# A change to a kernel

A Trainium2 kernel in raw Bass. Each change is traced through the code before it is run; then its result is given, and at the end why.

## The inputs

From the reference program:

~~~python
kernel_name = 'mk_flamingo_gated_d2_seqx_r8_c0b0f7'
~~~

The reference program's inputs, by name, type and shape:

~~~text
x: float32 [64, 64, 256]
ctx_512: float32 [64, 64, 64]
g_xattn: float32 [2]
g_ffn: float32 [2]
L0_ffn_gate_w: float32 [64, 256]
L0_ffn_gu_w: float32 [64, 128, 256]
L0_ffn_dp_w: float32 [64, 256, 64]
L0_ffn_sh_gate_w: float32 [64, 256]
L0_ffn_sh_up_w: float32 [64, 256]
L0_ffn_sh_down_w: float32 [256, 64]
L0_ffn_sh_gate1_w: float32 [1, 256]
L1_xattn_Wc: float32 [256, 256]
L1_xattn_bc: float32 [256]
L1_ffn_w_fc: float32 [1024, 256]
L1_ffn_w_proj: float32 [256, 1024]
~~~

## The kernel

This version passes the check below. Parts that the changes do not touch are left out, as marked.

~~~python
import numpy as np
import concourse.bass as bass
from concourse import mybir
ALU = mybir.AluOpType
ACT = mybir.ActivationFunctionType
AX = mybir.AxisListType
F32 = mybir.dt.float32
F16 = mybir.dt.float16
BF16 = mybir.dt.bfloat16
I32 = mybir.dt.int32
RMAX = bass.bass_isa.ReduceOp.max
P = 128
B, S, H = 64, 64, 256
C = 64
NT = B * S // P
G = 4
E, I = 64, 64
NPAIR = E // 2
CH = 512
NCH = B * S // CH
# ... lines 21 to 31 left out
HALF = (14, 18)
HT = HALF[0]
HX = max(HALF)
FROM = (0, HT, NT)
GT = 4
TILES = tuple(-(-(8 * n + E - 1) // GT) * GT for n in HALF)
TMAX = max(TILES)
NG = TILES[0] // GT
NGG = sum(TILES) // GT
# ... lines 41 to 45 left out
EPS = 1e-5
# ... lines 47 to 57 left out
NXG = 4
# ... lines 59 to 63 left out
def const_columns():
    at, out = 0, {}
    for name, width in (("ident", P), ("ones0", 8), ("ones1", 4), ("part0", 2), ("part1", 1)):
        out[name] = (at, width)
        at += width
    return out, at
def attention_table():
# ... lines 71 to 77 left out
    for layer, (nk, d) in enumerate(LAYERS):
        put(f"ones{layer}", np.arange(nk)[None, :] % 2 == (r >= S))
        rp = 2 * P // nk
        put(f"part{layer}", (r % 64 // rp == np.arange(64 // rp)[None, :]) * (r % rp < 2 * d))
    return t
def route_columns():
    at, out = 0, {}
    for name, width in (("tri", P), ("ones", P), ("ident", P), ("eid", E), ("base", E), ("upto", E), ("below", E), ("part", E)):
        out[name] = (at, width)
        at += width
    return out, at
def route_table():
# ... lines 90 to 102 left out
    put("part", (r == np.arange(E)[None, :]) / P)
    return t
def tile_columns():
    at, out = 0, {}
    for name, width in (("tix", TMAX), ("t128", TMAX), ("thr", HX), ("ebase", 1)):
        out[name] = (at, at + width)
        at += width
    return out, at
# ... lines 111 to 121 left out
def own_table():
    r, out = np.arange(P)[:, None], []
    for nk, d in LAYERS:
        out.append(np.repeat(-1.0 * (r % (2 * P // nk) - 2 * d == np.arange(2)[None, :]), S, axis=1))
# ... lines 126 to 132 left out
def inside(t):
    return not known(t) or 0 <= t < NT
def past(t, n):
    return not known(t) or t >= n
def sweep(eng, step, last, lead=4):
# ... lines 138 to 142 left out
    for t in range(NT - 4, last + 1):
# ... lines 144 to 157 left out
def flamingo_block(nc, x_in, ctx, ctxT, gates, consts, wpairs, wsmall, wshdown, wc_in, bc_in, wfc_in, wproj_in, out):
    sb = lambda name, shape, dt=F32: nc.alloc_sbuf_tensor(name, shape, dt)
# ... lines 160 to 166 left out
    KDS = sb("KDS", [P, 2 * NKD, 2 * S])
# ... lines 168 to 171 left out
    epsilon = sb("epsilon", [P, 1])
# ... lines 173 to 175 left out
    mv = sb("mv", [P, 4, 2])
    mvr, ver, rsr = sb("mvr", [P, NT, 2]), sb("ver", [P, NT, 1]), sb("rsr", [P, NT, 1])
    ve = sb("ve", [P, 4, 1])
# ... lines 179 to 198 left out
    XG = [carve([G, P]) for _ in range(NXG)]
    Q1 = [carve([G, P], F16) for _ in range(2)]
    Q2 = [carve([G, P]) for _ in range(2)]
    K16 = [carve([2, 4 * S], F16) for _ in range(2)]
# ... lines 203 to 265 left out
    W8X = ver[:, 0:8 * (HALF[1] - 16), :].rearrange("p (t k) a -> p t (k a)", k=8)
# ... lines 267 to 297 left out
    bank8 = nc.alloc_psum_tensor("bank", [P, 8 * 512], F32)
    bank = [bank8[:, n * 512:(n + 1) * 512] for n in range(8)]
# ... lines 300 to 325 left out
    d_x, d_kd, d_ctx = ([sem(f"{n}{part}") for part in range(parts)] for n, parts in (("d_x", 3), ("d_kd", 2), ("d_ctx", 3)))
    PARTS = ((0, 8), (8, 24), (24, B))
    d_wf, ve2, rs2 = sem("d_wf"), sem("ve2"), sem("rs2")
# ... lines 329 to 333 left out
    lnames = ("stats", "mv", "ve", "rs", "out")
    LNA = {n: sem("ln_" + n) for n in lnames}
    LND = {n: sem("lnd_" + n) for n in ("stats", "mv", "out")}
    names = ("t1_ready", "q_ready", "vd_set", "vd_ready", "k16_ready", "mx_ready", "mx_done", "t2_ready", "q2_ready",
# ... lines 338 to 341 left out
    STAT_BASE = [0, NT, 2 * NT, 0]
    LNS = [LNA, LNA, LNA, LND]
    xv = x_in.rearrange("(n p) h -> p n h", p=P)
    ov = out.rearrange("(n p) h -> p n h", p=P)
    def gu_view(t, at):
        return RW[:, bass.ds(2 * t, 2), at:at + KT * P].rearrange("p e (m i) -> p e m i", i=I)
    def tile_x(t):
        return x[:, bass.ds(t, 1), :].rearrange("p a h -> p (a h)") if not known(t) else x[:, t, :]
    def attention_shape(layer):
        nk, d = LAYERS[layer]
        return nk, d, nk // 2, C + nk, G * nk * S // 512, nk // 4
    def value_blocks(layer, j, half):
        nk, d = LAYERS[layer]
        return VD[j][half * S:(half + 1) * S].rearrange("p b (n h w) -> p b n h w", h=2, w=P // nk)[:, :, :, half, 0:d]
    def value_rows(layer, t, half):
        d = LAYERS[layer][1]
        return V[half * S:(half + 1) * S, bass.ds(t * 2, 2), :].rearrange("p b (n r) -> p b n r", r=2 * d)[:, :, :, half * d:(half + 1) * d]
# ... lines 359 to 362 left out
    TABLE_DONE = 4 * NHALF + 11
    TOP = ("top", "negated", "replaced", "mask", "sum")
    INNER_STEPS = ("gate", "product", "low", "gain")
    PLACE = ("weighted", "position", "first8", "index")
    def top_at(step, t):
        return len(TOP) * t + TOP.index(step) + 1
    def inner_at(step, t):
        return len(INNER_STEPS) * t + INNER_STEPS.index(step) + 1
    def place_at(step, t):
        return len(PLACE) * t + PLACE.index(step) + 1
    mnames = ("xd", "gu", "sl", "in", "ih", "ih2", "il", "dn", "ye", "ya", "ix", "key", "key8", "wt8", "wt", "cb", "w8")
    M = {n: sem("m_" + n) for n in mnames}
    fnames = ("mxt", "mxr", "mxs", "tp_ready", "xf_ready", "am_done", "amx", "ams", "abs_ready", "c_done", "sx_ready", "u_done", "x8_ready",
              "wam", "was", "wabs", "wc_done", "wu_done", "w8_ready", "hm_done",
              "hr", "fs", "h_ready", "r_ready", "hs_ready", "hc_done", "hu_done", "h8_ready", "y_ready", "y_done")
    F = {n: sem("f_" + n) for n in fnames}
    with nc.Block() as block:
        def kd_done(t, q, layer):
            nk = LAYERS[layer][0]
            each = 16 * nk // NKD
            before = 0 if layer == 0 else 16 * LAYERS[0][0] * NT // NKD
            return before + each * (t + NKD - q) if known(t) else t * each + (before + each * (NKD - q))
        FILLS = 16 * NHALF * (NPAIR - 1)
        IX_DONE = NHALF + NT + 1
        ADDS = 8
        BIAS_FROM, BIAS_DONE = 8, 19
        def group_at(g):
            return int(g >= NG), (g - NG if g >= NG else g) * GT
        def half_of(t):
            return int(t >= HT)
# ... lines 393 to 398 stand in the diff
            sp.dma_start(x[:, 0:4, :], xv[:, 0:4, :]).then_inc(d_x[0], 16)
            for n, g in enumerate(gates):
                sp.dma_start(gate[:, 2 * n:2 * n + 2], g.rearrange("(a d) -> a d", a=1).to_broadcast([P, 2])).then_inc(d_small, 16)
            def own_rows(layer):
                nk, d = LAYERS[layer]
                a = CW + RCW + TCW + layer * 2 * S
                rp = 2 * P // nk
                for n in range(nk // 2):
                    at = slice(n * rp + 2 * d, n * rp + 2 * d + 2)
                    sp.dma_start(KDS[at], consts[at, a:a + 2 * S].unsqueeze(1).to_broadcast([2, 2 * NKD, 2 * S])).then_inc(d_own, 16)
            def keys(g, layer, first=0, last=None):
                nk, d = LAYERS[layer]
                if g >= 2:
                    sp.wait_ge(A[layer]["sc_ready"], 4 * (g - 1) * nk // 2)
                for k in range(first, last or nk):
                    at = k // 2 * (2 * P // nk) + k % 2 * d
                    sp.dma_start(KDS[at:at + d, g % 2 * 8:g % 2 * 8 + 8, k % 2 * S:(k % 2 + 1) * S],
                                 ctxT[k * d:(k + 1) * d, 8 * g * S:8 * (g + 1) * S].rearrange("c (b s) -> c b s", b=8)).then_inc(d_kd[g % 2], 16)
            def values(part, halves=(0, 1)):
                b0, b1 = PARTS[part]
                for half in halves:
                    sp.dma_start(V[half * S:(half + 1) * S, b0:b1, :], ctx[b0:b1].rearrange("b t c -> t b c")).then_inc(d_ctx[part], 16)
            sp.wait_ge(kd_zero, 1)
            own_rows(0)
            keys(0, 0)
            values(0)
            def pair(n, dst, done):
                sp.dma_start(dst[0].rearrange("p m e i -> p (m e i)"), wpairs[:, bass.ds(n, 1), 0:KT * 2 * P].rearrange("p a w -> p (a w)")).then_inc(done, 16)
                for half in range(2):
                    sp.dma_start(dst[1][half * I:(half + 1) * I], wpairs[:, bass.ds(n, 1), KT * 2 * P:PW].rearrange("(e i) a w -> i e (a w)", e=2)).then_inc(done, 16)
# ... lines 429 to 434 left out
            def pads(n):
                e0, e1 = E * n // (NPAIR - 2), E * (n + 1) // (NPAIR - 2)
                for h in range(NHALF):
                    pad = xs[h][0:E * RS, :].rearrange("(e r) w -> r e w", r=RS)[0:P]
                    sp.dma_start(pad[:, e0:e1, :], ZERO.unsqueeze(1).to_broadcast([P, e1 - e0, XW])).then_inc(d_fill, 16)
                    if n == 0:
                        sp.dma_start(xs[h][E * RS:E * RS + P, :], ZERO).then_inc(d_fill, 16)
            for n in range(2, NPAIR):
# ... lines 443 to 449 left out
                if n in (2, 3):
                    at = slice(12 + 10 * (n - 2), 22 + 10 * (n - 2))
                    sp.dma_start(x[:, at, :], xv[:, at, :]).then_inc(d_x[2], 16)
# ... lines 453 to 499 left out
                        keys(t, 1)
                    sp.dma_start(bc, bc_in.rearrange("(a d) -> a d", a=1)).then_inc(d_late, 16)
            sp.wait_ge(M["cb"], ADDS * HT)
            values(0)
            sp.wait_ge(M["dn"], NGG)
            sp.dma_start(WF, wfc_in).then_inc(d_wf, 16)
            sp.dma_start(WP, wproj_in).then_inc(d_wf, 16)
            sp.dma_start(wc, wc_in).then_inc(d_late, 16)
            values(1)
            sp.wait_ge(A[1]["sc_ready"], LAYERS[1][0] // 2)
            values(2)
            for t in range(2, NT // 4):
                keys(t, 1)
            with sp.Fori(0, NCH) as c:
                for i in range(2):
                    sp.wait_ge(F["y_done"], 2 * c + i + 1)
                    stand_alone(sp, side_s)
                    sp.dma_start(ov[:, bass.ds(c * TPC + 2 * i, 2), :], YO[i].rearrange("p (a h) -> p a h", h=H)).then_inc(stored[i], 16)
            for i in range(2):
                sp.wait_ge(stored[i], 16 * NCH)
        @block.gpsimd
        def _(pool):
            pool.memset(neghalf[:, :], -0.5).then_inc(half_set, 1)
            pool.memset(epsilon[:, :], EPS).then_inc(half_set, 1)
            pool.memset(ZERO, 0.0).then_inc(half_set, 1)
            pool.wait_ge(half_set, 3)
            def rstd(t, j, layer):
                n, l = STAT_BASE[layer] + t + 1, LNS[layer]
                pool.wait_ge(l["mv"], n)
                pool.tensor_tensor(ve[:, j, :], mv[:, j, 1:2], epsilon[:, :], ALU.add).then_inc(l["ve"], 1)
# ... lines 530 to 545 stand in the diff
                hk = nk // 2
                ones = cv(f"ones{layer}")
                if layer == 0:
                    pool.wait_ge(d_small, 16 * 3)
                else:
                    pool.wait_ge(M["gu"], NGG * GT)
                for j in range(2):
                    pool.memset(VD[j].rearrange("p b w -> p (b w)"), 0.0).then_inc(a["vd_set"], 1)
                for q in range(NXG):
                    pool.memset(XG[q].rearrange("p g w -> p (g w)"), 0.0).then_inc(a["vd_set"], 1)
                pool.wait_ge(a["vd_set"], 2)
                for j in range(2):
                    for b in range(2):
                        pool.tensor_copy(VD[j][:, b, :].rearrange("p (k w) -> p k w", k=nk)[:, :, d], ones).then_inc(a["vd_set"], 1)
                def step(t, q):
                    j = q % 2
                    if layer == 0 and inside(t - 1):
                        pool.wait_ge(whi_done, 2 * t)
                        stand_alone(pool, side_v)
                        pool.tensor_tensor(gu_view(t - 1, SW), stage[1 - j][0].rearrange("p m e i -> p e m i"), gu_view(t - 1, 0), ALU.subtract).then_inc(wlo_done, 1)
                    if layer == 0 and inside(t + 3):
                        rstd(t + 3, 1 - j, 0)
                    if layer == 1 and (inside(t + 4) or inside(t - 3)):
                        deviations(t, j)
                    if layer == 0 and inside(t + 1):
                        if known(t) and t in (-1, 3, 11):
                            pool.wait_ge(d_ctx[(-1, 3, 11).index(t)], 32)
                        if past(t, 1):
                            pool.wait_ge(a["pv_ready"], t)
                            stand_alone(pool, side_v)
                        pool.tensor_tensor(VD[1 - j].rearrange("p b (n h w) -> p (b n) h w", h=2, w=P // nk)[:, :, :, 0:d],
                                           V[:, bass.ds((t + 1) * 2, 2), :].rearrange("p b (n h d) -> p (b n) h d", h=2, d=d),
                                           ones[:, 0:2].unsqueeze(1).unsqueeze(3).to_broadcast([P, 2 * npair, 2, d]), ALU.mult).then_inc(a["vd_ready"], 1)
                    if layer == 0 and inside(t - 1):
                        pool.wait_ge(wlo_done, 2 * t - 1)
                        stand_alone(pool, side_v)
                        pool.wait_ge(a["vd_ready"], min(t + 2, NT) if known(t) else t + 2)
                        stand_alone(pool, side_v)
                        pool.tensor_tensor(RW[I:P, bass.ds(2 * t - 2, 2), KT * P:SW], stage[1 - j][1][I:P],
                                           RW[I:P, bass.ds(2 * t - 2, 2), KT * P:SW], ALU.subtract).then_inc(wlo_done, 1)
                        pool.wait_ge(wlo_done, 2 * t)
                        stand_alone(pool, side_v)
                if layer == 0:
                    sweep(pool, step, LAST[layer], 12)
                else:
                    for t in range(-3, LAST[layer] + 1):
                        if t == -3:
                            deviations(t - 1, 0)
                        if t >= 1:
                            for n in range(asked(t), min(asked(t) + 2, asked(t + 1))):
                                gather(8 * HT + n)
                        step(t, t % NKD)
                        if t == -3:
                            for i in range(2):
                                pool.wait_ge(d_ys[i], 16 * len(range(i, NGG, 2)))
# ... lines 601 to 607 stand in the diff
                    pool.wait_ge(got[n % NGOT], got_count(n % NGOT, n))
                if k == 0 and t >= NSLOT:
                    pool.wait_ge(M["cb"], ADDS * (t - NSLOT + 1))
                pool.indirect_dma_start(SLOTS[half_of(t)][t % NSLOT][:, k * H:(k + 1) * H], None, ys[half_of(t)],
                                        bass.IndirectOffsetOnAxis(ap=idx[:, t, k:k + 1], axis=0)).then_inc(got[n % NGOT], 16)
            attention(0, A[0])
            pool.wait_ge(A[0]["x_done"], NT)
            def batch_deviations(t):
                n, l = STAT_BASE[1] + t + LNB, LNS[1]
                pool.wait_ge(l["mv"], n)
                pool.tensor_tensor(ver[:, t:t + LNB, :], mvr[:, t:t + LNB, 1:2], epsilon[:, :].unsqueeze(1).to_broadcast([P, LNB, 1]), ALU.add).then_inc(l["ve"], LNB)
                pool.wait_ge(l["ve"], n)
                pool.tensor_tensor(rsr[:, t:t + LNB, :], ver[:, t:t + LNB, :], neghalf[:, :].unsqueeze(1).to_broadcast([P, LNB, 1]), ALU.pow).then_inc(l["rs"], LNB)
            batch_deviations(0)
            for t in range(NT):
                if t in (1, 3, 5):
                    batch_deviations((t + 1) // 2 * LNB)
                pool.wait_ge(R_["lo"], t + 1)
                pool.wait_ge(R_["place"], place_at("index", t))
                for n in range(t * 8, t * 8 + 8):
                    if n >= NSENT:
                        pool.wait_ge(sent[n % NSENT], 16 * (n // NSENT))
                    pool.indirect_dma_start(xs[half_of(t)], bass.IndirectOffsetOnAxis(ap=at_row[:, t, n % 8:n % 8 + 1], axis=0), ROW[t % NROW], None).then_inc(sent[n % NSENT], 16)
            for i in range(NSENT):
                pool.wait_ge(sent[i], sent_count(i, NT))
            pool.wait_ge(M["wt"], 1)
            pool.memset(KDS[:, :, :].rearrange("p b t -> p (b t)"), 0.0).then_inc(kd_zero, 1)
            pool.wait_ge(M["ix"], IX_DONE)
            for i in range(2):
                pool.wait_ge(d_ys[i], 16 * len(range(i, NG, 2)))
# ... lines 638 to 640 left out
            def rounded_x(c):
# ... lines 642 to 644 left out
                pool.tensor_tensor(uu, uu, cc, ALU.add).then_inc(F["u_done"], 1)
# ... lines 646 to 651 left out
        def _(act):
# ... lines 653 to 660 left out
            def attention(layer, a):
                nk, d, npair, w, nmx, nsc = attention_shape(layer)
                act.wait_ge(a["vd_set"], 6 + NXG)
                def exps(t, j, n):
                    if past(t, 2):
                        act.wait_ge(a["pv_ready"], t - 1)
                    act.wait_ge(a["sc_ready"], t * npair + n + 1)
                    act.activation(EX[4 * j + n], bank[4 + n], ACT.Exp, scale=d ** -0.5).then_inc(a["ex_ready"], 1)
                def step(t, q):
# ... lines 670 to 673 left out
                    if inside(t):
                        for n in range(npair // 2):
# ... lines 676 to 679 left out
                    if inside(t):
                        for n in range(npair // 2, npair):
# ... lines 682 to 715 left out
            def high(t):
                act.wait_ge(LNA["out"], NT + t + 1)
# ... lines 718 to 799 left out
                                   scale=FS[:, 11:12]).then_inc(F["sx_ready"], 1)
            for c in range(NCH):
                magnitudes(c)
            act.wait_ge(F["fs"], 1)
            def squares(c, j):
                def square(f):
                    n = c * NFP + f
                    act.wait_ge(F["r_ready"], n + 1)
                    if past(c, 1) or f >= 2:
                        act.wait_ge(F["hu_done"], n - 1)
                    act.activation(HS[f % 2], R[f % 2], ACT.Square).then_inc(F["hs_ready"], 1)
                for f in range(NFP):
                    if past(c, 1) or f >= 2:
                        act.wait_ge(F["hs_ready"], c * NFP + f - 1)
                    act.wait_ge(F["h_ready"], NCH * NF // FGRP + c * NF + 2 * f + 2)
                    act.activation(R[f % 2], bank8[:, f % 2 * 2 * CH:(f % 2 + 1) * 2 * CH], ACT.Relu, scale=FS[:, 22:23]).then_inc(F["r_ready"], 1)
                    if f:
                        square(f - 1)
                square(NFP - 1)
            tiles(act, NCH, squares)
        @block.vector
        def _(dve):
            def stats(t, j, layer):
                n, l = STAT_BASE[layer] + t + 1, LNS[layer]
                dve.bn_stats(st[:, j, :], tile_x(t)).then_inc(l["stats"], 1)
                dve.wait_ge(l["stats"], n)
                stand_alone(dve, side_v)
                dve.bn_aggr(mv[:, j, :], st[:, j, :]).then_inc(l["mv"], 1)
            def batch_stats(t):
                n, l = STAT_BASE[1] + t + 1, LNS[1]
# ... lines 830 to 835 stand in the diff
                    dve.wait_ge(l["rs"], t + 1)
                dve.tensor_scalar(dst, src, mv[:, j, 0:1], rs[:, j, :], ALU.subtract, ALU.mult).then_inc(l["out"], 1)
            def biggest(dst, src, done):
                dve.tensor_reduce(dst, src, AX.X, ALU.max, apply_absolute_value=True).then_inc(done, 1)
            def spread(k, n):
                dve.wait_ge(F["mxt"], n)
                dve.tensor_reduce(FS[0:k, 4:5], TURNED[n - 1][0:k, :], AX.X, ALU.max).then_inc(F["mxr"], 1)
                dve.wait_ge(F["mxr"], n)
                dve.tensor_copy(SPREAD[0:k, :], FS[0:k, 4:5].to_broadcast([k, P])).then_inc(F["mxs"], 1)
            def weight_scales(s):
                if s == 0:
                    dve.wait_ge(d_wf, 32)
                    biggest(FS[:, 1:2], WF, F["wam"])
                elif s == 1:
                    biggest(FS[:, 2:3], WP, F["wam"])
                elif s == 2:
                    spread(2, 1)
                else:
                    dve.wait_ge(F["amx"], 1)
                    dve.tensor_scalar(FS[:, 9:11], BACK[0][:, 0:2], 1.0 / FP8_MAX, 1e-6, ALU.mult, ALU.max).then_inc(F["was"], 1)
                    dve.wait_ge(F["was"], 1)
                    dve.reciprocal(FS[:, 12:14], FS[:, 9:11]).then_inc(F["was"], 1)
                    dve.wait_ge(F["was"], 2)
                    dve.tensor_scalar(FS[:, 18:20], FS[:, 12:14], GRID, None, ALU.mult).then_inc(F["was"], 1)
            def quantise(src, inv, cc, uu, n, kind):
                dve.wait_ge(F[{"w": "wabs", "": "abs_ready"}[kind]], n + 1)
                dve.tensor_scalar(cc, cc, FLOOR, None, ALU.max).then_inc(F[kind + "c_done"], 1)
                dve.wait_ge(F[kind + "c_done"], n + 1)
                dve.scalar_tensor_tensor(uu, src, inv, cc, ALU.mult, ALU.add).then_inc(F[kind + "u_done"], 1)
            def weight_rounding(n):
                part = slice((n % 2) * 2 * CH, (n % 2 + 1) * 2 * CH)
                src = (WF, WP)[n // 2][:, part]
                dst = (WF8, WP8)[n // 2].rearrange("p k f -> p (k f)")[:, part]
                quantise(src, FS[:, 12 + n // 2:13 + n // 2], CW8[n % 2], UW8[n % 2], n, "w")
                dve.wait_ge(F["wu_done"], n + 1)
                dve.tensor_tensor(dst, UW8[n % 2], CW8[n % 2], ALU.subtract).then_inc(F["w8_ready"], 1)
            def attention(layer, a):
                nk, d, npair, w, nmx, nsc = attention_shape(layer)
                gpu, hk = G // nmx, nk // 2
                ln = 0 if layer == 0 else 2
                if layer == 0:
                    dve.memset(KDS[:, :, :].rearrange("p b t -> p (b t)"), 0.0).then_inc(kd_zero, 1)
                    dve.wait_ge(tanh_done, 1)
                    dve.wait_ge(half_set, 3)
                else:
                    dve.wait_ge(tanh_done, 1)
                dve.wait_ge(d_own, 16 * (npair if layer == 0 else 6))
                def heads(ap):
# ... lines 884 to 891 stand in the diff
                o = bank[1].rearrange("p (g k w) -> p g k w", g=G, k=nk)
                def inverse(t):
                    dve.wait_ge(a["ot_ready"], t + 1)
                    dve.reciprocal(RC[:, :, 0:nk], o[:, :, :, d]).then_inc(a["rc_done"], 1)
                def weighted(t, j):
                    dve.wait_ge(a["rc_done"], t + 1)
                    dve.tensor_tensor(heads(ON[j]), o[:, :, :, 0:d],
                                      RC[:, :, 0:nk].unsqueeze(3).to_broadcast([P, G, nk, d]), ALU.mult).then_inc(a["on_ready"], 1)
                def query(t, j, q):
                    norm(t, j, ln, XG[q].rearrange("p g (n w) -> p g n w", n=npair)[:, :, :, 0:2 * d].rearrange("p g n (k d) -> p g n k d", d=d),
                         tile_x(t).rearrange("p (n k g d) -> p g n k d", n=npair, g=G, d=d))
                def short_keys(t, q):
                    if past(t, 2):
                        dve.wait_ge(a["mx_ready"], (t - 1) * nmx)
                    dve.wait_ge(d_kd[q // 4], kd_done(t, q, layer))
                    stand_alone(dve, side_v)
                    for n in range(nk // 4):
                        mm = dve.tensor_scalar(K16[q % 2][:, :, n * 2 * S:(n + 1) * 2 * S], KD[q], cv(f"part{layer}")[:, n:n + 1], None, ALU.mult)
                    mm.then_inc(a["k16_ready"], 1)
                def first_step(t, q):
                    j = q % 2
                    if inside(t + 1):
                        maxima(t + 1, (q + 1) % NXG, 0)
                        maxima(t + 1, (q + 1) % NXG, 1)
                    if inside(t - 2):
                        inverse(t - 2)
                    if inside(t + 3):
                        if known(t) and t == -3:
                            dve.wait_ge(d_x[0], 16)
# ... lines 921 to 924 left out
                        dve.bn_stats(st[:, 1 - j, :], tile_x(t + 3)).then_inc(LNA["stats"], 1)
                    if inside(t - 2):
                        weighted(t - 2, j)
                    if inside(t + 3):
                        dve.wait_ge(LNA["stats"], t + 4)
                        stand_alone(dve, side_v)
                        dve.bn_aggr(mv[:, 1 - j, :], st[:, 1 - j, :]).then_inc(LNA["mv"], 1)
# ... lines 932 to 936 left out
                    if inside(t - 2):
                        dve.wait_ge(a["on_ready"], t - 1)
                        dve.scalar_tensor_tensor(tile_x(t - 2), ON[j], tg[:, 0:1], tile_x(t - 2), ALU.mult, ALU.add).then_inc(a["x_done"], 1)
# ... lines 940 to 944 left out
                def second_step(t, q):
# ... lines 946 to 949 left out
                    sums_within(t, 0)
                    if inside(t - 2):
                        inverse(t - 2)
                    sums_within(t, 1)
                    if inside(t - 2):
                        weighted(t - 2, j)
                    sums_within(t, 2)
                    if inside(t - 3):
                        dve.wait_ge(a["y_ready"], t - 2)
                        dve.scalar_tensor_tensor(tile_x(t - 3), bank[6][:, H:2 * H], tg[:, 1:2], tile_x(t - 3), ALU.mult, ALU.add).then_inc(a["x_done"], 1)
                    if inside(t + 2):
                        short_keys(t + 2, (q + 2) % NKD)
                    sums_within(t, 3)
                    if t + 4 >= 1 and (inside(t + 3) or inside(t - 4)):
                        dve.wait_ge(rs2, t + 4)
                    if inside(t - 4):
                        if past(t, 6):
                            dve.wait_ge(F["tp_ready"], t - 5)
                        norm(t - 4, 2 + j, 3, XD[j], tile_x(t - 4))
                    if inside(t + 3):
                        query(t + 3, 1 - j, (q + 3) % NXG)
                    if inside(t - 4):
                        dve.wait_ge(LND["out"], t - 3)
                        dve.tensor_reduce(AM[:, bass.ds(t - 4, 1)], XD[j], AX.X, ALU.max, apply_absolute_value=True).then_inc(F["am_done"], 1)
                    sums_within(t, 4)
                    if inside(t - 3):
                        dve.wait_ge(a["x_done"], t - 2)
                        stats(t - 3, 3 - j, 3)
                    sums_within(t, 5)
                    if inside(t + 4):
# ... lines 980 to 989 stand in the diff
                            weight_scales(t + 1)
                        if 2 <= t < 4:
                            weight_scales(t)
                        if 5 <= t < 9:
                            weight_rounding(t - 5)
            attention(0, A[0])
            dve.wait_ge(A[0]["x_done"], NT)
            dve.wait_ge(d_route, 16 * 2)
            dve.tensor_copy(small_h[:, :, 0:E], smf[:, :, 0:E]).then_inc(R_["small"], 1)
            dve.tensor_copy(small_h[:, :, E:E + 1], smf[:, :, E + 2 * I:E + 2 * I + 1]).then_inc(R_["small"], 1)
            dve.wait_ge(R_["small"], 2)
            dve.tensor_tensor(small_l[:, :, 0:E], smf[:, :, 0:E], small_h[:, :, 0:E], ALU.subtract).then_inc(R_["small"], 1)
            dve.tensor_tensor(small_l[:, :, E:E + 1], smf[:, :, E + 2 * I:E + 2 * I + 1], small_h[:, :, E:E + 1], ALU.subtract).then_inc(R_["small"], 1)
            dve.wait_ge(R_["split"], 1)
            dve.tensor_tensor(RW[:, E, SW:EW].rearrange("p (k w) -> p k w", k=KT), smf[:, :, E:E + 2 * I],
                              RW[:, E, 0:KT * P].rearrange("p (k w) -> p k w", k=KT), ALU.subtract).then_inc(R_["split"], 1)
            def shared_weights():
                dve.wait_ge(R_["shared"], 1)
                dve.tensor_tensor(RW[I:P, E, KT * P:SW], shared[I:P], RW[I:P, E, KT * P:SW], ALU.subtract).then_inc(R_["shared"], 1)
            def normalise(t):
                if t >= 2:
                    dve.wait_ge(R_["lo"], t - 1)
                l = LNS[1]
                dve.wait_ge(l["rs"], STAT_BASE[1] + t + 1)
                dve.tensor_scalar(XN[t % 2], tile_x(t), mvr[:, t, 0:1], rsr[:, t, :], ALU.subtract, ALU.mult).then_inc(l["out"], 1)
            def low(t):
                dve.wait_ge(R_["hi"], t + 1)
                dve.tensor_tensor(ROW[t % NROW][:, H:2 * H], XN[t % 2], ROW[t % NROW][:, 0:H], ALU.subtract).then_inc(R_["lo"], 1)
            def shared_inner(t):
                dve.wait_ge(R_["sth"], t + 1)
                dve.scalar_tensor_tensor(SGU[0:I], STH[0:I], 1.0, bank[6][0:I, 0:P], ALU.add, ALU.mult).then_inc(R_["inner"], 1)
# ... lines 1021 to 1029 left out
            def shared_gain(t):
# ... lines 1031 to 1034 left out
                dve.tensor_scalar(sg[j], th[j], 1.0, gain_scale, ALU.add, ALU.mult).then_inc(R_["inner"], 1)
            def shared_out(t):
# ... lines 1037 to 1039 left out
                dve.scalar_tensor_tensor(tile_x(t), bank[7][:, 0:H], sg[j], tile_x(t), ALU.mult, ALU.add).then_inc(R_["xadd"], 1)
            def top(t):
# ... lines 1042 to 1060 left out
                dve.tensor_tensor(SUM[1 - j], before, MK[j], ALU.add).then_inc(R_["top"], 1)
            def places(t):
# ... lines 1063 to 1069 left out
                dve.scalar_tensor_tensor(P1[:, t, :], bank[4 + j][:, 0:E], 1.0, MK[j], ALU.add, ALU.mult).then_inc(R_["place"], 1)
# ... lines 1071 to 1073 left out
                dve.tensor_scalar(at_row[:, t, :], p8[j], -1.0, None, ALU.add).then_inc(R_["place"], 1)
# ... lines 1075 to 1097 left out
            dve.tensor_reduce(ntw[0:E], GTC[0:E], AX.X, ALU.add).then_inc(R_["table"], 1)
# ... lines 1099 to 1104 left out
            dve.tensor_tensor(OFF, bank[5][:, 0:NHALF * E].rearrange("p (h e) -> p h e", h=NHALF), rcv("base").unsqueeze(1).to_broadcast([P, NHALF, E]),
# ... lines 1106 to 1116 left out
            for h in range(NHALF):
                dve.scalar_tensor_tensor(RO[0:1, h, :], bank[7][0:1, h * TMAX:(h + 1) * TMAX], -1.0, tcv("t128")[0:1], ALU.mult, ALU.add).then_inc(R_["table"], 1)
# ... lines 1119 to 1121 left out
            dve.scalar_tensor_tensor(RO[0:1], est, float(RS), RO[0:1], ALU.mult, ALU.add).then_inc(R_["table"], 1)
            dve.wait_ge(R_["table"], 4 * NHALF + 10)
            dve.tensor_scalar(TAB[0:1, :, 1, :], RO[0:1], float(E * RS), None, ALU.min).then_inc(R_["table"], 1)
            def own_places(h):
                own = P1[:, FROM[h]:FROM[h + 1], :]
                dve.scalar_tensor_tensor(own, OFF[:, h:h + 1, :].to_broadcast([P, HALF[h], E]), float(P), own, ALU.mult, ALU.add).then_inc(M["ix"], 1)
# ... lines 1128 to 1130 left out
            def own_index():
                dve.wait_ge(M["ix"], NHALF + NT)
                dve.wait_ge(d_fill, FILLS)
                dve.tensor_scalar(idx[:, :, :], P8, -1.0, None, ALU.add).then_inc(M["ix"], 1)
            def keys_of(n):
# ... lines 1136 to 1139 left out
                dve.scalar_tensor_tensor(EB, u, 0.0, rcv("eid").unsqueeze(1).to_broadcast([P, 2, E]), ALU.is_gt, ALU.mult).then_inc(M["key"], 1)
                dve.wait_ge(M["key"], k + 1)
                dve.scalar_tensor_tensor(KA, u, 0.125, EB, ALU.mult, ALU.add).then_inc(M["key"], 1)
# ... lines 1143 to 1149 left out
                dve.scalar_tensor_tensor(KB, KB, 2.0 ** 17, EB, ALU.mult, ALU.add).then_inc(M["key"], 1)
# ... lines 1151 to 1177 left out
            def shares(n):
                step = 2 ** 23 + 2 ** 22
                if n == 0:
                    dve.wait_ge(M["key8"], NT // 2)
                    dve.tensor_scalar(flat(W8), flat(K8A), float(step), None, ALU.add).then_inc(M["wt8"], 1)
# ... lines 1183 to 1188 left out
                if n == 2:
                    dve.wait_ge(M["wt8"], 4)
                    dve.scalar_tensor_tensor(flat(K8A), flat(K8B), 2.0 ** -17, flat(K8A), ALU.mult, ALU.add).then_inc(M["wt8"], 1)
                    dve.wait_ge(M["wt8"], 5)
                    dve.tensor_reduce(SUW, K8A, AX.X, ALU.add).then_inc(M["wt8"], 1)
                if n == 3:
# ... lines 1195 to 1199 left out
                    dve.tensor_tensor(W8, K8A, SUW.unsqueeze(2).to_broadcast([P, NT, 8]), ALU.mult).then_inc(M["wt"], 1)
# ... lines 1201 to 1204 left out
                    own_places(g)
                elif g < NHALF + 8:
                    for t in range(4 * (g - NHALF), 4 * (g - NHALF) + 4):
                        own_first8(t)
                elif g == NHALF + 8:
                    own_index()
                elif NHALF + 9 <= g < NHALF + 9 + NT:
                    n = g - NHALF - 9
                    (keys_of, keys_first8)[n % 2](n // 2)
                elif NHALF + 9 + NT <= g < NHALF + 11 + NT:
                    for n in range(2):
                        shares(2 * (g - NHALF - 9 - NT) + n)
                elif g == NHALF + 11 + NT:
                    dve.wait_ge(M["wt"], 1)
                    dve.tensor_copy(W8L, W8[:, HT:HT + 16, :]).then_inc(M["w8"], 1)
                    dve.tensor_copy(W8X, W8[:, HT + 16:NT, :]).then_inc(M["w8"], 1)
            def combine(m):
                t, n = m // ADDS, m % ADDS
                w = (W8[:, t, :] if t < HT else W8L[:, t - HT, :] if t < HT + 16 else W8X[:, t - HT - 16, :])
                rows = SLOTS[half_of(t)][t % NSLOT].rearrange("p (k h) -> p k h", k=8)
                if n == 0:
                    got_all(dve, t)
                    if t == HT:
                        dve.wait_ge(M["w8"], 2)
                else:
                    dve.wait_ge(M["cb"], m)
                dve.scalar_tensor_tensor(tile_x(t), rows[:, n, :], w[:, n:n + 1], tile_x(t), ALU.mult, ALU.add).then_inc(M["cb"], 1)
            def sums_beside(g, part):
                first, last = (min(max((4 * (g - NG - 8) + part + z) * HT * ADDS // (4 * (NGG - NG - 8)), 0), HT * ADDS) for z in range(2))
                for m in range(first, last):
# ... lines 1235 to 1241 stand in the diff
                dve.wait_ge(R_["tp"], NT + 2 * g + 2)
                if g >= 2:
                    dve.wait_ge(M["gu"], (g - 1) * GT)
                dve.tensor_copy(XTP[g % 2][:, 2:4], tpm[1]).then_inc(M["xd"], 1)
            turned_rows(0)
            for j in range(2):
                dve.memset(IL[j][I:P].rearrange("p q t -> p (q t)"), 0.0).then_inc(il_zero, 1)
            for g in range(NGG + 1):
                j = g % 2
                if g + 1 < NGG:
                    turned_rows(g + 1)
                sums_beside(g, 0)
                if g < NGG:
                    dve.wait_ge(M["gu"], (g + 1) * GT)
                    dve.wait_ge(M["sl"], g + 1)
                    if g >= 2:
                        dve.wait_ge(M["ih"], g - 1)
                        dve.wait_ge(M["il"], g - 1)
                    dve.tensor_tensor(IN[j], gub[j][I:P, :], SL[j], ALU.mult).then_inc(M["in"], 1)
                sums_beside(g, 1)
                if g >= 1:
                    i = g - 1
                    dve.wait_ge(M["dn"], i + 1)
                    if i >= 2:
                        dve.wait_ge(d_ys[i % 2], 16 * (i // 2))
                    dve.tensor_copy(YS[i % 2][:, 0:2, :], yb[i % 2][0]).then_inc(M["ye"], 1)
                sums_beside(g, 2)
                if g < NGG:
                    dve.wait_ge(M["ih"], g + 1)
                    if g >= 2:
# ... lines 1272 to 1298 left out
            def largest(c, half):
                n = 2 * c + half
                dve.wait_ge(F["h_ready"], n + 1)
                dve.tensor_reduce(HM[:, n:n + 1], bank8[:, half * FGRP * CH:(half + 1) * FGRP * CH], AX.X, ALU.max).then_inc(F["hm_done"], 1)
# ... lines 1303 to 1310 left out
            dve.tensor_reduce(FS[:, 6:7], HM[:, :], AX.X, ALU.max).then_inc(F["hr"], 1)
# ... lines 1312 to 1339 left out
            def finish(c, j):
                for i in range(2):
# ... lines 1342 to 1344 left out
                    dve.scalar_tensor_tensor(YO[i], bank[4 + 2 * j + i][:, :], FS[:, 23:24],
                                             x[:, bass.ds(c * TPC + 2 * i, 2), :].rearrange("p a h -> p (a h)"),
                                             ALU.mult, ALU.add).then_inc(F["y_done"], 1)
# ... lines 1348 to 1350 left out
        def _(pe):
# ... lines 1352 to 1356 left out
            def attention(layer, a):
                nk, d, npair, w, nmx, nsc = attention_shape(layer)
                gpu, hk = G // nmx, nk // 2
                if layer == 0:
                    pe.wait_ge(d_small, 16 * 3)
                ln = STAT_BASE[0 if layer == 0 else 2]
                def maxima(t, j, gp):
                    if past(t, 1) or gp >= 1:
                        pe.wait_ge(a["mx_done"], t * nmx + 2 * gp)
                    stand_alone(pe, side_p)
                    last = [None, None]
                    for g in range(2 * gpu):
                        for b in range(2):
                            for r in range(2):
                                rows = slice(r * 64, (r + 1) * 64)
                                last[r] = pe.matmul(bank[2 + r][b * S:(b + 1) * S, g * hk * S:(g + 1) * hk * S],
                                                    Q1[j][rows, gp * 2 * gpu + g, b * S:(b + 1) * S], K16[j][rows, b, 0:hk * S],
                                                    start=True, stop=True)
                    for mm in last:
                        mm.then_inc(a["mx_ready"], 1)
                def scores(t, q):
                    if past(t, 1):
                        pe.wait_ge(a["ex_ready"], t * npair)
                    rp = P // npair
                    for b in range(2):
                        for n in range(npair):
                            rows = slice(n * rp, (n + 1) * rp)
                            mm = pe.matmul(bank[4 + n][:, b * 256:(b + 1) * 256], KD[q][rows, b, :], Q2[q % 2][rows, :, b * S:(b + 1) * S],
# ... lines 1385 to 1387 left out
                def values(t, j):
                    pe.wait_ge(a["vd_ready"], (layer + 1) * (t + 1))
                    pe.wait_ge(a["ex_ready"], (t + 1) * npair)
                    if past(t, 1):
                        pe.wait_ge(a["on_ready"], t)
                    cg = P // npair
                    for b in range(2):
                        for n in range(npair):
# ... lines 1396 to 1398 left out
                def step(t, q):
# ... lines 1400 to 1413 left out
                    if inside(t + 1):
                        for gp in range(1, nmx // 2):
                            maxima(t + 1, 1 - j, gp)
                    if inside(t + 2):
                        pe.wait_ge(LNA["out"], ln + t + 3)
                        if past(t, -1):
                            pe.wait_ge(a["q2_ready"], min(t + 1, NT) if known(t) else t + 1)
                        for g in range(G):
                            mm = pe.transpose(bank[0][:, g * P:(g + 1) * P], XG[(q + 2) % NXG][:, g, :], ident)
# ... lines 1423 to 1425 left out
                    if inside(t + 1):
                        pe.wait_ge(a["mx_done"], (t + 2) * nmx)
                        pe.wait_ge(a["q_ready"], min(t + 3, NT) if known(t) else t + 3)
                        for g in range(G):
                            mm = pe.transpose(bank[0][:, g * P:(g + 1) * P], XG[(q + 1) % NXG][:, g, :], ident)
# ... lines 1431 to 1442 left out
                    if inside(t - 2) and layer == 1:
# ... lines 1444 to 1447 left out
                        pe.matmul(bank[6][:, H:2 * H], one16[0:BK].to_broadcast([BK, P]), BROW, start=True, stop=False)
# ... lines 1449 to 1451 left out
                    if layer == 1 and inside(t - 4):
                        pe.wait_ge(LND["out"], t - 3)
# ... lines 1454 to 1458 left out
                pe.wait_ge(d_own, 16 * (npair if layer == 0 else 6))
# ... lines 1460 to 1526 left out
            for h in range(NHALF):
                o = bank[5][:, h * E:(h + 1) * E]
                pe.matmul(o, ntf[0:E, h:h + 1].to_broadcast([E, P]), rcv("below")[0:E, :], start=True, stop=False)
                mm = pe.matmul(o, padf[0:E, h:h + 1].to_broadcast([E, P]), rcv("part")[0:E, :], start=False, stop=True)
# ... lines 1531 to 1604 left out
            def hidden(c, f, at):
                for k in range(KT):
                    mm = pe.matmul(bank[at][:, :], WF8[:, k, f * P:(f + 1) * P], X8[:, k, bass.ds(c * CH, CH)],
# ... lines 1608 to 1654 left out
def kernel(**inputs):
# ... lines 1656 to 1665 left out
    arrays = {
        "x": a["x"].reshape(B * S, H),
        "ctx": ctx,
        "ctxT": ctx.transpose(2, 0, 1).reshape(C, B * S),
# ... lines 1670 to 1686 left out
    out = nc.dram_tensor("out", (B * S, H), F32, kind="ExternalOutput").ap()
# ... lines 1688 to 1690 left out
    return r.results[0]["out"].reshape(B, S, H)
~~~

## The check

Each version is built for the chip and then run in the instruction-level simulator with its race detector on. The run must end, and the outputs must be finite and agree with the reference within bounds. A version can fail by a data race, a semaphore race, a deadlock, NaN or inf, wrong values, a read of memory that it has not written, or a refusal by the build. The simulator fills memory that was never written with NaN and refuses most reads of bytes that still belong to an earlier tile.

## Change 1, to the kernel above

~~~diff
--- before.py
+++ after.py
@@ -393,6 +393,9 @@
         def got_all(eng, tile):
             for i in range(NGOT):
                 eng.wait_ge(got[i], got_count(i, 8 * (tile + 1)))
+        def columns_of(t, j):
+            a, z = (j if inside(t + 4) else 3 - j), (3 - j if inside(t - 3) else j)
+            return slice(min(a, z), max(a, z) + 1, abs(z - a) or 1), 1 + (a != z)
         @block.sync
         def _(sp):
             sp.dma_start(cst[:, :], consts[:, 0:CW]).then_inc(d_small, 16)
@@ -530,16 +533,8 @@
                 pool.wait_ge(l["ve"], n)
                 pool.tensor_tensor(rs[:, j, :], ve[:, j, :], neghalf[:, :], ALU.pow).then_inc(l["rs"], 1)
             def deviations(t, j):
-                n = t + 5
-                if inside(t + 4):
-                    pool.wait_ge(LNA["mv"], STAT_BASE[2] + t + 5)
-                if inside(t - 3):
-                    pool.wait_ge(LND["mv"], t - 2)
-                a, z = (j if inside(t + 4) else 3 - j), (3 - j if inside(t - 3) else j)
-                at = slice(min(a, z), max(a, z) + 1, abs(z - a) or 1)
-                k = 1 + (a != z)
-                pool.tensor_tensor(ve[:, at, :], mv[:, at, 1:2], epsilon[:, :].unsqueeze(1).to_broadcast([P, k, 1]), ALU.add).then_inc(ve2, 1)
-                pool.wait_ge(ve2, n)
+                at, k = columns_of(t, j)
+                pool.wait_ge(ve2, t + 5)
                 pool.tensor_tensor(rs[:, at, :], ve[:, at, :], neghalf[:, :].unsqueeze(1).to_broadcast([P, k, 1]), ALU.pow).then_inc(rs2, 1)
             def attention(layer, a):
                 nk, d, npair, w, nmx, _ = attention_shape(layer)
@@ -601,7 +596,7 @@
                         for n in range(asked(t) + (2 if t >= 1 else 0), asked(t + 1)):
                             gather(8 * HT + n)
             def asked(t):
-                return max(2 * (t + 3), 0) if t < 0 else min(7 + (8 * HALF[1] - 7) * t // 25, 8 * HALF[1])
+                return 0 if t < -2 else min(8 + ADDS * HALF[1] * (t + 1) // 29, ADDS * HALF[1])
             def gather(n):
                 t, k = n // 8, n % 8
                 if n >= NGOT:
@@ -830,6 +825,13 @@
                 dve.bn_stats(st[:, t % 4, :], tile_x(t)).then_inc(l["stats"], 1)
                 dve.wait_ge(l["stats"], n)
                 dve.bn_aggr(mvr[:, t, :], st[:, t % 4, :]).then_inc(l["mv"], 1)
+            def widened(t, j):
+                if inside(t + 4):
+                    dve.wait_ge(LNA["mv"], STAT_BASE[2] + t + 5)
+                if inside(t - 3):
+                    dve.wait_ge(LND["mv"], t - 2)
+                at, k = columns_of(t, j)
+                dve.tensor_scalar(ve[:, at, :], mv[:, at, 1:2], EPS, None, ALU.add).then_inc(ve2, 1)
             def norm(t, j, layer, dst, src):
                 l = LNS[layer]
                 if layer == 0:
@@ -884,8 +886,15 @@
                     return ap.rearrange("p (k g d) -> p g k d", g=G, d=d)
                 def maxima(t, q, u):
                     gp, r = u // 2, u % 2
+                    n, rp = npair // 2, P // npair
+                    if layer == 1:
+                        if r == 0:
+                            dve.wait_ge(a["mx_ready"], t * nmx + u + 2)
+                            dve.tensor_reduce(XG[q].rearrange("p g (r w) -> p r g w", r=2)[:, :, :, 2 * d:2 * d + 2],
+                                              bank8[:, 2 * 512:4 * 512].rearrange("p (r g k t) -> p r g k t", r=2, k=2, t=S),
+                                              AX.X, ALU.max).then_inc(a["mx_done"], 2)
+                        return
                     dve.wait_ge(a["mx_ready"], t * nmx + u + 1)
-                    n, rp = npair // 2, P // npair
                     dve.tensor_reduce(XG[q][:, gp * 2 * gpu:(gp + 1) * 2 * gpu, :].rearrange("p g (m w) -> p g m w", w=rp)[:, :, r * n:(r + 1) * n, 2 * d:2 * d + 2],
                                       bank[2 + r].rearrange("p (g n k t) -> p g n k t", n=n, k=2, t=S),
                                       AX.X, ALU.max).then_inc(a["mx_done"], 1)
@@ -980,10 +989,13 @@
                         if t + 4 >= HT:
                             dve.wait_ge(M["cb"], ADDS * (t + 5))
                         stats(t + 4, j, ln)
+                    if inside(t + 4) or inside(t - 3):
+                        widened(t, j)
                 if layer == 0:
                     sweep(dve, first_step, LAST[layer], 12)
                 else:
                     stats(0, 0, ln)
+                    widened(-4, 0)
                     for t in range(-3, LAST[layer] + 1):
                         second_step(t, t % NKD)
                         if -1 <= t < 1:
@@ -1235,7 +1247,7 @@
                     combine(m)
             SUM_PARTS = 6
             def sums_within(t, part):
-                first, last = (min(max((SUM_PARTS * (t - 1) + part + z) * HALF[1] * ADDS // (SUM_PARTS * 27), 0), HALF[1] * ADDS) for z in range(2))
+                first, last = (min(max((SUM_PARTS * (t + 1) + part + z) * HALF[1] * ADDS // (SUM_PARTS * 29), 0), HALF[1] * ADDS) for z in range(2))
                 for m in range(first, last):
                     combine(HT * ADDS + m)
             def turned_rows(g):
~~~

### Trace

1. The diff, hunk by hunk.
 - Hunk 1: new helper `columns_of(t, j)`, giving a column slice and count for `ve`, `mv` and `rs`.
 - Hunk 2: the Pool `deviations` loses its add and its `LNA["mv"]`/`LND["mv"]` waits. It keeps `wait_ge(ve2, t + 5)` and the pow into `rs`, which increments `rs2`.
 - Hunk 3: `asked(t)` changes, so the Pool gathers into `SLOTS` (semaphores `got`) are paced differently.
 - Hunk 4: new Vector `widened`, which reads `mv`, writes `ve` and increments `ve2`.
 - Hunk 5: layer 1 `maxima` reads banks 2 and 3 in one reduce and increments `mx_done` by 2.
 - Hunk 6: `widened` is called at the end of `second_step` and once as `widened(-4, 0)`.
 - Hunk 7: `sums_within` starts two steps earlier and spreads over 29 steps rather than 27 (semaphore `cb`).

2. Columns. For t = -4, j = 0: `inside(t + 4)` holds and `inside(t - 3)` does not, so a = z = 0 and the slice is 0:1 with count 1. For t = 10, j = 0: a = 0, z = 3, giving slice 0:4:3 with count 2. For j = 1: a = 1, z = 2, giving slice 1:3:1. For t = 34, j = 0: a = z = 3. These match `stats(t + 4, j, ln)` and `stats(t - 3, 3 - j, 3)`. The helper closes.

3. Does `ve2` reach t + 5? `widened(-4)` makes it 1 and each step adds one. The condition `inside(t + 4) or inside(t - 3)` holds for t = -4..27 and 3..34, with no gap, and the Pool call has the same condition. The numbers agree: `widened(t)` brings `ve2` to t + 5.

4. Could `widened(t)` overwrite `ve` columns that Pool still reads? The same columns were last used at t - 2. Step t has already passed `dve.wait_ge(rs2, t + 4)`, which is met by `deviations(t - 1)`, later on Pool than `deviations(t - 2)`. That closes the reuse of `ve`. The reads of `mv` are covered by the `LNA["mv"]` wait at 2*NT + t + 5 and the `LND["mv"]` wait at t - 2, both now on Vector. The operands are SBUF fp32 and the scalar is an immediate, which is legal.

5. The merged reduce. The table widths `ones0` 8 and `ones1` 4 go with nk = 8 and 4, so layer 1 has `nmx` = 4*4*64//512 = 2. Its input, bank8 columns 1024:2048, splits as r 2, g 4, k 2, t 64. Its output is r 2, g 4, w 2 after the reduction over t. The shapes agree, and one `tensor_reduce` across several banks already appears in `largest`.
 PE increments `mx_ready` on the last matmul of each r, and the wait t*2 + 2 needs both. `mx_done` advances by 2, so PE's waits at t*nmx and (t + 2)*nmx are met, while u = 1 returns without an increment. The Trainium skill says engines sharing a bank and quadrant must be kept apart by semaphore; these two waits do that for banks 2 and 3. Closed.

6. Do the combines supply the Vector engine's wait on itself? At step t with t + 4 >= 14 it waits `cb` >= 8*(t + 5). Let C(t) be the combines of the second half issued by the end of step t: (6*(t + 1) + 6)*144 // 174 = 144*(t + 2)//29. At t = 10, C = 59 against 8 needed. At t = 26, 139 against 136. At t = 27, 144 against 144. This wait is safe.

7. Are the gathers issued early enough for the combines? Each tile's first combine calls `got_all(dve, t)`, which waits for `got_count(i, 8 * (tile + 1))` on every `got`, so all eight gathers of that tile must be issued and landed. The body of `got_count` is left out, but its argument names every gather of the tile.
 On Pool, iteration t first issues up to two gathers if t >= 1, then calls `step(t, ...)` with `deviations(t, j)`, and only then issues the rest up to `asked(t + 1)`. `deviations(t)` waits `ve2` >= t + 5, met only by `widened(t)` at the end of Vector step t, after all six `sums_within` parts. Every combine of step t must therefore live on gathers issued before `deviations(t)`: `asked(t)` for t < 1, and at most `asked(t) + 2` for t >= 1.

8. First trips, with `asked(t)` = 8 + 144*(t + 1)//29.
 - `asked(-3)` = 0 and `asked(-2)` = 8 + (-144//29) = 8 - 5 = 3. `asked(-1)` = 8, `asked(0)` = 8 + 4 = 12 and `asked(1)` = 17.
 - Pool t = -3 issues n = 0..2, t = -2 issues 3..7, and t = -1 issues 8..11. At t = 0 there is no early pair, because of `if t >= 1`.
 - Vector step -1: C(-1) = 4, so combines 0..3 of tile 14 need n = 0..7, which were all issued by the end of Pool iteration -2. Good.
 - Vector step 0: part 4 runs from 10*144//174 = 8 to 11*144//174 = 9, so it issues m = 8. That is HT*8 + 8 = 120, tile 15, n == 0, so `got_all(dve, 15)` runs. It needs n = 8..15.

9. Only n = 8..11 of those were issued. n = 12..15 belong to Pool's `range(asked(0), asked(1))`, after `step(0)`, which waits for `ve2` >= 5. At that moment `ve2` is 4, from `widened(-4)` to `widened(-1)`. `widened(0)` sits behind part 4 of step 0 on Vector. Vector waits for the gathers, Pool waits for `widened(0)`, and neither can move.

10. Did the old counts avoid this? Old combines through step t were 144*t//27, beginning at t = 1, with 7 + 137*t//25 + 2 gathers before `deviations(t)`. At t = 1: 5 combines, 8 gathers needed, 14 issued. At t = 2: 10 combines, 16 needed, 19 issued. At t = 5: 26 combines, 32 needed, 36 issued. The old `deviations` also waited on the end of Vector step t through `mv`, and there the pacing held. The disagreement is therefore new.

11. Is the shortage confined to t = 0? At t = 5, C(5) = 1008//29 = 34, so m = 32 needs 40 gathers, while `asked(5) + 2` = 8 + 29 + 2 = 39. It recurs there. At t = 1: 14 combines, 16 needed, 19 available; t = 2: 19 combines, 24 needed, 24 available.

12. Could another line issue n = 12..15 earlier? Lines 638 to 640, before layer 1, are left out. The printed loop issues every second-half gather from 0 itself, so an earlier issue there would be a duplicate. The `cb` wait in `gather` can only delay gathers further.

13. The handover of the variance add and the merged reduce both close. The new pacing does not: at step 0 the first combine of tile 15 needs four gathers that Pool issues only after a pow that waits for the end of that same step. The cycle depends on program order alone, so it holds on every schedule, and no fault met earlier was found. The forecast is a deadlock between Vector and Pool.

Verdict before the run: it deadlocks (chance of passing: 4 in 100).

### Result

The version deadlocked.

~~~text
DeadlockException: Deadlock detected!
simulate(): machine quiescent with 9 timeline(s) still parked — deadlock:
  Core 0: DVE waits for PL, PL waits for DVE.
  The program has branches, so an instruction said to be still to come may never run.
  Core 0: DVE is stuck at I-14300 (EventSemaphore, just before kernel.py:1243): sent0 (Sem111) is 1232 and must be >= 1248. PL I-6092 (DMACopy, kernel.py:606) would add 16, but comes 4 instructions after I-6084, where PL is stuck; 26 more instructions would add to it.
  Core 0: PL is stuck at I-6084 (TensorTensor, kernel.py:538): ve2 (Sem128) is 4 and must be >= 5. DVE I-14308 (TensorScalarPtr, kernel.py:834) would add 1, but comes 6 instructions after I-14300, where DVE is stuck; 34 more instructions would add to it.
  Core 0: PE is stuck at I-35972 (EventSemaphore, just before kernel.py:1442): mx_done1 (Sem170) is 4 and must be >= 6. DVE I-14311 (TensorReduce, kernel.py:893) would add 2, but comes 9 instructions after I-14300, where DVE is stuck; 29 more instructions would add to it.
  Core 0: ACT is stuck at I-9178 (TensorCopy, kernel.py:684): t2_ready1 (Sem171) is 2 and must be >= 3. PE I-35976 (Matmult, kernel.py:1442) would add 1, but comes 4 instructions after I-35972, where PE is stuck; 13 more instructions would add to it.
  Core 0: SP is stuck at I-3669 (DMACopy, kernel.py:418)
~~~

## Trying a fix

Steps 8 and 9 found it. DVE stops at I-14300 on `sent0` at 1232 of 1248, in `got_all` for tile 15; PL stops at I-6084 on `ve2` at 4 of 5, the gathers behind it. The repair makes `asked(t)` cover whole tiles for every combine through step t, which also cures step 11's t = 5.

~~~diff
--- before.py
+++ after.py
@@ -597,5 +597,5 @@
                             gather(8 * HT + n)
             def asked(t):
-                return 0 if t < -2 else min(8 + ADDS * HALF[1] * (t + 1) // 29, ADDS * HALF[1])
+                return -(-min(max(ADDS * HALF[1] * (t + 2) // 29, 0), ADDS * HALF[1]) // ADDS) * ADDS
             def gather(n):
                 t, k = n // 8, n % 8
~~~

Before `deviations(t)`, Pool has now issued every gather for combines through step t: 8 at -1, 16 at 0, 40 at 5, 144 at 27. Slot reuse is the counter-risk: with two slots, a gather of relative tile q needs 8(q - 1) combines, and even the early pair needs only combines through step t. `NSLOT` and what the slots share memory with are left out, so a race there or a later fault remains possible. Chance of passing: 85 in 100.

The patched version passed the check.

The run confirms that the new `asked(t)` removes the deadlock, and that no race or later fault follows in the simulator; the patched version was not run on a chip. It cures the fault and keeps the 29-step combines, `widened` and the merged reduce. Some gathers now come one Pool iteration later than in the failed version: 0 to 2, and also 16 and 24 to 26, among others. The same line mends t = 5. `NSLOT` stays unseen.

## Why change 1 failed

The deciding rule comes from the code's program order: combines of step t may use only gathers that Pool issues before `deviations(t)`, because `widened(t)` follows all six parts of that step. Before the change, combines began later and the gather counts kept a margin over them, as step 10 counts.

A chip would hang as well, because these waits stand in each engine's own program order; the Trainium skill's hang page names unsatisfiable semaphore waits as a cause.

The trace in hindsight. Steps 8 and 9 decided it, and the failing run bears them out.

Step 12 ruled out lines 638 to 640 by argument, without seeing them. The message bears it out in effect: the next add to the awaited semaphore is a Pool DMACopy behind the stuck TensorTensor.

Step 7 rested on the left-out body of `got_count`; the missing 16 agrees with its reading. The second shortage, at t = 5, was never reached in the failing run. The patched version issues 40 gathers there for the 40 needed, and it passed.

To carry over. When a change repaces both a producer and a consumer on two engines that also wait on each other once per step, count at each step, the first ones included, what the producer has issued before its own wait against what the consumer needs before the increment that releases it.
